# Ordered path: per-quad edge weights and one-hot matrices kept in one joint SBUF tile and one joint DRAM buffer, with new load and one-hot timing in the later layers

A Trainium2 kernel in Tile, reviewed for correctness before it was run.

## The reference

~~~python
import numpy as np
import jax
import jax.numpy as jnp
def _softmax(x, axis=-1):
    return jax.nn.softmax(x, axis=axis)
def _gelu(x):
    return jax.nn.gelu(x, approximate=True)
def _silu(x):
    return jax.nn.silu(x)
def _sigmoid(x):
    return jax.nn.sigmoid(x)
def _layernorm(x, axis=-1, eps=1e-05):
    m = jnp.mean(x, axis=axis, keepdims=True)
    v = jnp.var(x, axis=axis, keepdims=True)
    return (x - m) / jnp.sqrt(v + eps)
def _scatter_add(tgt, idx, src, axis=0):
    return tgt.at[idx].add(src)
def _segment_sum(src, seg, n):
    return jax.ops.segment_sum(src, seg, n)
kernel_name = 'mk_gnn_resnorm_d1_gnn_r16_c835c6'
def setup_inputs(seed: int=0):
    np.random.seed(seed)
    _w = jnp.asarray
    def _rec_inputs():
        import jax
        import jax.numpy as jnp
        _gk = jax.random.key(seed)
        x = -0.0006008 + 1.001 * jax.random.normal(jax.random.fold_in(_gk, 1), (6250, 256), jnp.float32)
        src = jax.random.randint(jax.random.fold_in(_gk, 2), (100000,), 0, 6250, jnp.int32)
        dst = jnp.minimum((6250 * jax.random.uniform(jax.random.fold_in(_gk, 3), (100000,)) ** 2.0).astype(jnp.int32), 99999)
        _o = jnp.argsort(dst, stable=True)
        src = src[_o]
        dst = dst[_o]
        edge_attr_32 = 0.000398968 + 1.00027 * jax.random.normal(jax.random.fold_in(_gk, 11), (100000, 32), jnp.float32)
        edge_type_3 = jax.random.randint(jax.random.fold_in(_gk, 13), (100000,), 0, 3, jnp.int32)
        return (x, src, dst, edge_attr_32, edge_type_3)
    x, src, dst, edge_attr_32, edge_type_3 = _rec_inputs()
    def _L0_gnn_setup():
        import jax, jax.numpy as jnp
        import numpy as np
        N_NODES = 625
        N_EDGES = 10000
        D = 256
        NUM_REL = 3
        NUM_DISTS = 32
        N_LAYERS = 3
        def _gcn_forward(x, edge_index, edge_type, edge_attr, weights, roots, biases, edge_w, edge_b):
            n = x.shape[0]
            src, dst = (edge_index[0], edge_index[1])
            ew = edge_attr @ edge_w + edge_b
            rel_masks = [(edge_type == i).astype(x.dtype) for i in range(NUM_REL)]
            inv_cnt = [1.0 / jnp.maximum(jax.ops.segment_sum(m, dst, num_segments=n), 1.0) for m in rel_masks]
            for l in range(N_LAYERS):
                residual = x
                msg = jax.nn.relu(x[src] * ew)
                out = jnp.zeros((n, D), dtype=x.dtype)
                for i in range(NUM_REL):
                    h = jax.ops.segment_sum(msg * rel_masks[i][:, None], dst, num_segments=n)
                    h = h * inv_cnt[i][:, None]
                    out = out + h @ weights[l, i]
                out = out + x @ roots[l] + biases[l]
                x = residual + jax.nn.relu(out)
            return x
        key = jax.random.key(seed)
        ks = jax.random.split(key, 12)
        s = 1.0 / np.sqrt(D)
        inp = {'x': jax.random.normal(ks[0], (N_NODES, D), dtype=jnp.float32), 'edge_index': jax.random.randint(ks[1], (2, N_EDGES), 0, N_NODES, dtype=jnp.int32), 'edge_type': jax.random.randint(ks[2], (N_EDGES,), 0, NUM_REL, dtype=jnp.int32), 'edge_attr': jax.random.normal(ks[3], (N_EDGES, NUM_DISTS), dtype=jnp.float32), 'weights': jax.random.normal(ks[4], (N_LAYERS, NUM_REL, D, D), dtype=jnp.float32) * s, 'roots': jax.random.normal(ks[5], (N_LAYERS, D, D), dtype=jnp.float32) * s, 'biases': jax.random.normal(ks[6], (N_LAYERS, D), dtype=jnp.float32) * 0.01, 'edge_w': jax.random.normal(ks[7], (NUM_DISTS, D), dtype=jnp.float32) * (1.0 / np.sqrt(NUM_DISTS)), 'edge_b': jax.random.normal(ks[8], (D,), dtype=jnp.float32) * 0.01}
        return inp
    _L0_gnn_all = _L0_gnn_setup()
    _L0_gnn_in = {k: v for k, v in _L0_gnn_all.items() if k in ('weights', 'roots', 'biases', 'edge_w', 'edge_b')}
    del _L0_gnn_all
    return {'x': x, 'src': src, 'dst': dst, 'edge_attr_32': edge_attr_32, 'edge_type_3': edge_type_3, 'L0_gnn_weights': _L0_gnn_in['weights'], 'L0_gnn_roots': _L0_gnn_in['roots'], 'L0_gnn_biases': _L0_gnn_in['biases'], 'L0_gnn_edge_w': _L0_gnn_in['edge_w'], 'L0_gnn_edge_b': _L0_gnn_in['edge_b']}
def reference(x, src, dst, edge_attr_32, edge_type_3, L0_gnn_weights, L0_gnn_roots, L0_gnn_biases, L0_gnn_edge_w, L0_gnn_edge_b):
    import jax
    import jax.numpy as jnp
    def _L0_gnn_ref(x, edge_index, edge_type, edge_attr, weights, roots, biases, edge_w, edge_b):
        import jax, jax.numpy as jnp
        import numpy as np
        N_NODES = 625
        N_EDGES = 10000
        D = 256
        NUM_REL = 3
        NUM_DISTS = 32
        N_LAYERS = 3
        def _gcn_forward(x, edge_index, edge_type, edge_attr, weights, roots, biases, edge_w, edge_b):
            n = x.shape[0]
            src, dst = (edge_index[0], edge_index[1])
            ew = edge_attr @ edge_w + edge_b
            rel_masks = [(edge_type == i).astype(x.dtype) for i in range(NUM_REL)]
            inv_cnt = [1.0 / jnp.maximum(jax.ops.segment_sum(m, dst, num_segments=n), 1.0) for m in rel_masks]
            for l in range(N_LAYERS):
                residual = x
                msg = jax.nn.relu(x[src] * ew)
                out = jnp.zeros((n, D), dtype=x.dtype)
                for i in range(NUM_REL):
                    h = jax.ops.segment_sum(msg * rel_masks[i][:, None], dst, num_segments=n)
                    h = h * inv_cnt[i][:, None]
                    out = out + h @ weights[l, i]
                out = out + x @ roots[l] + biases[l]
                x = residual + jax.nn.relu(out)
            return x
        return _gcn_forward(x, edge_index, edge_type, edge_attr, weights, roots, biases, edge_w, edge_b)
    edge_index = jnp.stack([src, dst])
    x = _layernorm(x + _L0_gnn_ref(x, edge_index, edge_type_3, edge_attr_32, L0_gnn_weights, L0_gnn_roots, L0_gnn_biases, L0_gnn_edge_w, L0_gnn_edge_b), axis=-1)
    return x
_drawn_inputs = setup_inputs
def setup_inputs(seed=0):
    import zlib
    import numpy as np
    out = dict(_drawn_inputs(seed))
    spreads = {}
    factors = {'L0_gnn_biases': 8.0, 'L0_gnn_edge_b': 8.0}
    for name, (base, spread) in spreads.items():
        noise = np.random.default_rng([zlib.crc32(name.encode()), seed]).standard_normal(out[name].shape)
        drawn = base * np.exp(spread * noise) if base else spread * noise
        out[name] = jnp.asarray(drawn.astype(out[name].dtype))
    for name, factor in factors.items():
        out[name] = (out[name] * factor).astype(out[name].dtype)
    return out
~~~

## The kernel before

This version passed the check below.

Parts that the change does not touch are left out, as marked.

~~~python
from contextlib import ExitStack
import concourse.bass as bass
import concourse.tile as tile
from concourse import mybir
from concourse.masks import make_identity
from concourse._compat import with_exitstack
F32 = mybir.dt.float32
BF = mybir.dt.bfloat16
I32 = mybir.dt.int32
AF = mybir.ActivationFunctionType
ALU = mybir.AluOpType
AX = mybir.AxisListType
PSUM = bass.MemoryType.PSUM
DRAM = bass.MemoryType.DRAM
EPS = 1e-5
def split_edges(n_edges):
    for p in range(128, 0, -1):
        if n_edges % p == 0:
            return p, n_edges // p
@with_exitstack
def general_path(
    ctx: ExitStack,
# ... lines 23 to 34 left out
):
    nc = tc.nc
    P = 128
    N, D = x.shape
    E, A = edge_attr.shape
    L, R = weights.shape[:2]
    NT = (N + P - 1) // P
    NP = NT * P
    K = R * NP
    HI = K // P
    NLAST = N - (NT - 1) * P
    EP, ET = split_edges(E)
    S = P - 1
    T = 4 * ((E // S + 1 + 3) // 4)
    ROWS = T * S + 1
    A1 = A + 1
    W = A + 3
    PAD = float(K + 1)
    DC = D // P
    NB = (R + 1) * DC
    const = ctx.enter_context(tc.tile_pool(name="const", bufs=1))
    dram = ctx.enter_context(tc.tile_pool(name="dram", bufs=1, space=DRAM))
    table = dram.tile([ROWS, W], F32, name="table")
    attr_t = dram.tile([A1, T * P], F32, name="attr_t")
    sums = dram.tile([K, D], F32, name="sums")
    x_mid = [dram.tile([N, D], F32, name=f"x_mid{l}") for l in range(L - 1)]
# ... lines 61 to 63 left out
    def after_all(ins, earlier):
        for e in earlier:
            tc.add_manual_dep(ins.ins, e.ins.name, mybir.DependencyInfo(
                mybir.DependencyClass.Sync, mybir.DependencyReason.DATA))
    ident = const.tile([P, P], F32, name="ident")
    make_identity(nc, ident)
    ident_b = const.tile([P, P], BF, name="ident_b")
    nc.vector.tensor_copy(ident_b, ident)
    iota_f = const.tile([P, P], F32, name="iota_f")
    nc.gpsimd.iota(iota_f, pattern=[[1, P]], base=0, channel_multiplier=0,
                   allow_small_or_imprecise_dtypes=True)
    rel = const.tile([P, P], F32, name="rel")
    nc.gpsimd.iota(rel, pattern=[[1, P]], base=0, channel_multiplier=-1,
                   allow_small_or_imprecise_dtypes=True)
    row_f = const.tile([P, 1], F32, name="row_f")
    nc.gpsimd.iota(row_f, pattern=[[1, 1]], base=0, channel_multiplier=1,
                   allow_small_or_imprecise_dtypes=True)
    before = const.tile([P, P], F32, name="before")
    nc.vector.tensor_scalar(before, rel, 0.0, None, op0=ALU.is_gt)
    after = const.tile([P, P], F32, name="after")
    nc.vector.tensor_scalar(after, rel, 0.0, None, op0=ALU.is_lt)
    shift = const.tile([P, P], F32, name="shift")
    nc.vector.tensor_scalar(shift, rel, 1.0, None, op0=ALU.is_equal)
    ones = const.tile([P, P], F32, name="ones")
    nc.vector.memset(ones, 1.0)
    b_sb = const.tile([1, L, D], F32, name="b_sb")
    nc.scalar.dma_start(b_sb, biases[None, :, :])
    ew_sb = const.tile([A1, D], F32, name="ew_sb")
    nc.scalar.dma_start(ew_sb[:A, :], edge_w)
    nc.scalar.dma_start(ew_sb[A:A1, :], edge_b[None, :])
    x0 = const.tile([P, NT, D], F32, name="x0")
# ... lines 95 to 99 left out
    inv = const.tile([P, HI], F32, name="inv")
    src_i = const.tile([P, T], I32, name="src_i")
    seg = const.tile([P, T], F32, name="seg")
    row_i = const.tile([P, T], I32, name="row_i")
    GA = 8
    with tc.tile_pool(name="keys", bufs=1) as keys, tc.tile_pool(name="hot", bufs=3) as hot, \
            tc.tile_pool(name="hist", bufs=1, space=PSUM) as hist_p:
        zero = keys.tile([P, 2048], F32, name="zero")
# ... lines 108 to 114 left out
        pad = keys.tile([P, W], F32, name="pad")
# ... lines 116 to 121 left out
        dst_i = keys.tile([EP, ET], I32, name="dst_i")
        nc.sync.dma_start(dst_i, dst.rearrange("(p t) -> p t", p=EP))
        typ_i = keys.tile([EP, ET], I32, name="typ_i")
        nc.sync.dma_start(typ_i, edge_type.rearrange("(p t) -> p t", p=EP))
        src_e = keys.tile([EP, ET], I32, name="src_e")
        nc.sync.dma_start(src_e, src.rearrange("(p t) -> p t", p=EP))
        lo_i = keys.tile([EP, ET], I32, name="lo_i")
        nc.vector.tensor_scalar(lo_i, dst_i, P - 1, None, op0=ALU.bitwise_and)
        hi_i = keys.tile([EP, ET], I32, name="hi_i")
        nc.vector.tensor_scalar(hi_i, dst_i, 7, None, op0=ALU.arith_shift_right)
        lo = keys.tile([EP, ET], BF, name="lo")
        nc.vector.tensor_copy(lo, lo_i)
        hi = keys.tile([EP, ET], BF, name="hi")
        nc.vector.scalar_tensor_tensor(hi, typ_i, float(NT), hi_i, op0=ALU.mult, op1=ALU.add)
        meta = keys.tile([EP, ET, 3], F32, name="meta")
        nc.vector.memset(meta[:, :, 0], 1.0)
        key = keys.tile([EP, ET], F32, name="key")
# ... lines 139 to 141 left out
        iota_b = keys.tile([P, HI if HI > P else P], BF, name="iota_b")
        nc.gpsimd.iota(iota_b, pattern=[[1, iota_b.shape[1]]], base=0, channel_multiplier=0,
                       allow_small_or_imprecise_dtypes=True)
        before_b = keys.tile([P, P], BF, name="before_b")
        nc.vector.tensor_copy(before_b, before)
        def one_hots(t0, g):
            oh_lo = hot.tile([EP, GA, P], BF, name="oh_lo")
            nc.vector.tensor_tensor(oh_lo[:, :g], iota_b[:EP, None, :P].to_broadcast([EP, g, P]),
                                    lo[:, t0:t0 + g, None].to_broadcast([EP, g, P]), op=ALU.is_equal)
            oh_hi = hot.tile([EP, GA, HI], BF, name="oh_hi")
# ... lines 152 to 154 left out
        count_p = hist_p.tile([P, HI], F32, name="count_p")
# ... lines 156 to 161 left out
        count = keys.tile([P, HI], F32, name="count")
        nc.vector.tensor_copy(count, count_p)
        least1 = keys.tile([P, HI], F32, name="least1")
        nc.vector.tensor_scalar(least1, count, 1.0, None, op0=ALU.max)
        nc.vector.reciprocal(inv, least1)
        run_a = keys.tile([P, HI], F32, name="run_a")
        run_b = keys.tile([P, HI], F32, name="run_b")
# ... lines 169 to 175 left out
        first_p = hist_p.tile([P, HI], F32, name="first_p")
        nc.tensor.matmul(first_p, before, count, start=True, stop=False)
        nc.tensor.matmul(first_p, ones, cur, start=False, stop=True)
        first = keys.tile([P, HI], F32, name="first")
        nc.vector.tensor_copy(first, first_p)
        used_p = hist_p.tile([P, HI], F32, name="used_p")
        nc.tensor.matmul(used_p, ident, first, start=True, stop=False, skip_group_check=True)
        place = keys.tile([EP, ET], F32, name="place")
        puts = []
        place_i = keys.tile([EP, ET], I32, name="place_i")
        with tc.tile_pool(name="rank", bufs=3) as rank, \
                tc.tile_pool(name="rank_p", bufs=2, space=PSUM) as rank_p:
            for t0 in range(0, ET, GA):
                g = min(GA, ET - t0)
                rec = rank.tile([EP, GA, W], F32, name="rec", bufs=4)
# ... lines 191 to 194 left out
                for h0 in range(0, g, 4):
                    h = min(4, g - h0)
                    row_p = rank_p.tile([P, 4, P], F32, name="row_p")
# ... lines 198 to 201 left out
                    lo_t = rank.tile([P, 4, P], F32, name="lo_t")
                    nc.vector.tensor_scalar(lo_t[:, :h, :EP], row_p[:, :h, :EP], row_f, None,
                                            op0=ALU.is_equal)
                    same = rank.tile([EP, 4, P], BF, name="same")
# ... lines 206 to 210 left out
                    for i0 in range(0, h, 2):
                        n = min(2, h - i0)
                        at_p = rank_p.tile([EP, 2, HI], F32, name="at_p")
                        for i in range(i0, i0 + n):
                            used = rank.tile([P, HI], F32, name="used", bufs=4)
# ... lines 216 to 223 left out
                        mine = rank.tile([EP, 2, HI], F32, name="mine")
# ... lines 225 to 235 left out
    with tc.tile_pool(name="prep1", bufs=1) as prep1, tc.tile_pool(name="prep", bufs=3) as prep, \
            tc.tile_pool(name="prep_p", bufs=2, space=PSUM) as prep_p:
        key1 = prep1.tile([P, T], F32, name="key1")
        for t0 in range(0, T, GA):
            g = min(GA, T - t0)
            rec = prep.tile([P, GA, W], F32, name="rec_s")
# ... lines 242 to 246 left out
            turned = prep.tile([A1, GA, P], F32, name="turned")
            for h0 in range(0, g, 4):
                h = min(4, g - h0)
                turn_p = prep_p.tile([A1, 4, P], F32, name="turn_p")
# ... lines 251 to 255 left out
        begins = prep1.tile([P, T, 2], F32, name="begins")
        for c0 in range(0, T, 512):
            c1 = min(T, c0 + 512)
            prev_p = prep_p.tile([P, 512], F32, name="prev_p")
# ... lines 260 to 262 left out
            seg_p = prep_p.tile([P, 512], F32, name="prev_p")
# ... lines 264 to 266 left out
        nowhere = prep1.tile([P, 1], F32, name="nowhere")
        nc.vector.tensor_scalar(nowhere, row_f, PAD, None, op0=ALU.add)
        minus = prep1.tile([P, 1], F32, name="minus")
        nc.vector.tensor_scalar(minus, nowhere, 1.0, -1.0, op0=ALU.add, op1=ALU.mult)
        done = prep1.tile([P, 1], F32, name="done")
        nc.vector.tensor_scalar(done, row_f, 0.0, None, op0=ALU.is_gt)
        for c0 in range(0, T, 200):
            c1 = min(T, c0 + 200)
            to_p = prep_p.tile([P, 200, 2], F32, name="to_p")
            for t0 in range(c0, c1, 4):
                h = min(4, c1 - t0)
                oh = prep.tile([P, 4, P], F32, name="oh_seg")
# ... lines 279 to 283 left out
            to = prep.tile([P, 200, 2], F32, name="to")
            nc.vector.tensor_copy(to[:, :c1 - c0], to_p[:, :c1 - c0])
            row_s = prep.tile([P, 200], F32, name="row_s")
# ... lines 287 to 290 left out
    state = ctx.enter_context(tc.tile_pool(name="state", bufs=1))
    x_sb = state.tile([P, NT, D], F32, name="x_sb")
    edge = ctx.enter_context(tc.tile_pool(name="edge", bufs=3))
    wpool = ctx.enter_context(tc.tile_pool(name="wpool", bufs=1))
    node = ctx.enter_context(tc.tile_pool(name="node", bufs=1))
    eps = const.tile([P, 1], F32, name="eps")
    nc.vector.memset(eps, EPS)
    def edge_phase(l, x_rows, readers):
        with tc.tile_pool(name=f"edge_p{l}", bufs=3, space=PSUM) as edge_p:
            last, puts = None, []
            for t0 in range(0, T, 2):
                if t0 % GA == 0:
                    g = min(GA, T - t0)
                    at = edge.tile([A1, GA, P], F32, name="at", bufs=2)
                    nc.sync.dma_start(at[:, :g, :].rearrange("a g p -> a (g p)"),
                                      attr_t[:, t0 * P:(t0 + g) * P])
                xs = edge.tile([P, 2, D], F32, name="xs", bufs=2)
                ew_p = edge_p.tile([P, 2, D], F32, name="ew_p")
# ... lines 309 to 314 left out
                oh = edge.tile([P, 2, P], F32, name="oh")
                nc.vector.tensor_tensor(oh, iota_f[:, None, :].to_broadcast([P, 2, P]),
                                        seg[:, t0:t0 + 2, None].to_broadcast([P, 2, P]), op=ALU.is_equal)
                prod = edge.tile([P, 2, D], F32, name="prod", bufs=2)
                nc.vector.tensor_mul(prod, ew_p, xs)
                msg = edge.tile([P, 2, D], F32, name="msg", bufs=2)
                nc.scalar.activation(msg, prod, AF.Relu)
                sum_p = edge_p.tile([P, 2, D], F32, name="sum_p")
# ... lines 323 to 329 left out
                res = edge.tile([P, 2, D], F32, name="res", bufs=2)
# ... lines 331 to 340 left out
    def load_weights(l):
        w_sb = wpool.tile([P, NB, D], F32, name="w_sb")
# ... lines 343 to 345 left out
    def node_phase(l, w_sb, x_in, x_out, puts):
        loads = []
        rows = sums.rearrange("(r c p) d -> c p r d", r=R, p=P)
        with tc.tile_pool(name=f"node_p{l}", bufs=2, space=PSUM) as node_p:
            for c in range(NT):
                n = P if c < NT - 1 else NLAST
                h = node.tile([P, R, D], F32, name="h", bufs=2)
                loads.append(nc.sync.dma_start(h, rows[c]))
                after_all(loads[-1], puts)
                hs = node.tile([P, R, D], F32, name="hs")
                nc.vector.tensor_mul(hs, h, inv[:, c::NT, None].to_broadcast([P, R, D]))
                t_p = node_p.tile([P, NB, P], F32, name="t_p")
# ... lines 358 to 361 left out
                t_s = node.tile([P, NB, P], F32, name="t_s")
                nc.scalar.activation(t_s[:, :NB // 2], t_p[:, :NB // 2], AF.Copy)
                nc.vector.tensor_copy(t_s[:, NB // 2:], t_p[:, NB // 2:])
                o_p = node_p.tile([P, D], F32, name="o_p")
# ... lines 366 to 373 left out
                y = node.tile([P, D], F32, name="y")
                nc.vector.tensor_add(y, x_sb[:, c, :], x0[:, c, :])
                stats = node.tile([P, nc.vector.BN_STATS_DIM], F32, name="stats")
                nc.vector.bn_stats(stats, y)
                mv = node.tile([P, nc.vector.BN_AGGR_DIM], F32, name="mv")
                nc.vector.bn_aggr(mv, stats)
                std = node.tile([P, 1], F32, name="std")
                nc.scalar.activation(std, mv[:, 1:2], AF.Sqrt, bias=eps)
                rstd = node.tile([P, 1], F32, name="rstd")
                nc.vector.reciprocal(rstd, std)
                o_s = node.tile([P, D], F32, name="o_s", bufs=2)
# ... lines 385 to 393 left out
def ordered_path(ctx, tc, x, attr_laid, A, weights, roots, biases, edge_w, edge_b, out, src, src_i, seg, place_i, consts, x_root,
                 first_rows, nodes, meta, flag, keep, filled, ready_ats):
    nc = tc.nc
    P = 128
    N, D = x.shape
    E = src.shape[0]
    L, R = weights.shape[:2]
    NT = (N + P - 1) // P
    T = (E + P - 1) // P
    T -= T % -2
    U = T // 2
    assert OCT * A == P
    DC = D // P
    WK = R * WIN
    AHEAD = 10
    Z, last = zone_of(N, E), last_pairs(N, E)
    ZU = first_zone(N, E)
# ... lines 411 to 423 left out
    dram = ctx.enter_context(tc.tile_pool(name="dram_o", bufs=1, space=DRAM))
    x_mid = [dram.tile([N + P, D], F32, name=f"x_mid{l}") for l in range(L - 1)]
    ew_all = [dram.tile([P, 4 * D], F32, name=f"ew_all{q}") for q in range(-(-U // 2))]
    oh_all = [dram.tile([P, 4 * WK], BF, name=f"oh_all{q}") for q in range(-(-U // 2))]
    table = dram.tile([(classes + 2 * Z) * P, D + 2], F32, name="zone_table")
    big = ctx.enter_context(tc.tile_pool(name="big", bufs=1, reuse_waits="tile"))
    only = ExitStack()
    early_pool = only.enter_context(tc.tile_pool(name="first", bufs=1, side="right"))
    ew_sb, bias, seed = staged(x_root)
    blank = early_pool.tile([P, D + 2], F32, name="blank")
    x_all = big.tile([P, NT, D], F32, name="x_all")
    acc = big.tile([P, DC + 1, R, ASIDE + 2 * P + WIN], F32, name="acc")
    inv = big.tile([P, NT, R], F32, name="inv")
    zero, eps, full_ones = filled
    def zero_acc(n0, n1):
        nc.scalar.activation(acc[:, :, :, n0:n1], zero[:, :, None, None].to_broadcast([P, DC + 1, R, n1 - n0]), AF.Copy)
    zero_acc(P, 3 * P)
    zero_at = {0: (3 * P, 4 * P), 2: (ASIDE, ASIDE + P), 4: (ASIDE + P, ASIDE + 2 * P + WIN), 6: (4 * P, 5 * P),
# ... lines 442 to 446 left out
    src_r = big.tile(list(src_i.shape), I32, name="src_r")
    src_e = big.tile([P, 2 * EARLY], I32, name="src_e")
    came = big.tile([P, 2 * EARLY, P], F32, name="came")
    came_i = came.bitcast(I32)
    edge = ctx.enter_context(tc.tile_pool(name="edge", bufs=2))
    all_rows = big.tile([P, ROWS, 2, 2, D + 1], F32, name="xs")
    nc.gpsimd.memset(all_rows.rearrange("p n k i d -> p (n k i) d")[:, :, D:], 1.0)
    rooms = [all_rows[:, n] for n in range(ROWS)]
    wpool = ctx.enter_context(tc.tile_pool(name="wpool", bufs=1))
    o_pool = ctx.enter_context(tc.tile_pool(name="o_p", bufs=1, space=PSUM))
    r_pool = ctx.enter_context(tc.tile_pool(name="r_p", bufs=1, space=PSUM))
# ... lines 458 to 464 left out
    def load_root(l):
        r_sb = wpool.tile([P, DC, D], F32, name="r_sb")
        nc.sync.dma_start(r_sb, roots[l].rearrange("(c p) e -> p c e", p=P))
        b_sb = wpool.tile([P, D], F32, name="b_sb")
        nc.sync.dma_start(b_sb, biases[l:l + 1, :].to_broadcast([P, D]))
        return r_sb, b_sb
    def load_at(g):
        if g in ready_ats:
            return ready_ats.pop(g)
        at = early_pool.tile([P, GROUP // 2, P], F32, name="at", bufs=2)
        nc.sync.dma_start(at.rearrange("p q e -> p (q e)"), attr_laid[g])
        return at
    def load_one_at(q):
        at = early_pool.tile([P, P], F32, name="at_q", bufs=2)
# ... lines 479 to 482 left out
    slot_i = early_pool.tile([P, zt], I32, name="slot_i")
    class_f = early_pool.tile([P, zt], F32, name="class_f")
    rank = early_pool.tile([P, zt], BF, name="rank")
    aside = early_pool.tile([P, 3 * SETTLE], F32, name="aside")
    slot_f = early_pool.tile([P, 3 * SETTLE], F32, name="slot_f")
    over_f = early_pool.tile([P, 3 * SETTLE], F32, name="over_f")
    iota_c = early_pool.tile([P, classes], BF, name="iota_c")
    before = early_pool.tile([P, P], BF, name="before")
    total = early_pool.tile([P, 4, classes], BF, name="total")
# ... lines 492 to 520 left out
    def sort_hot(g):
        hots[g] = early_pool.tile([P, 3, classes], BF, name="sort_hot")
# ... lines 523 to 526 left out
    def sort_count(g):
        n, t = len(tiles_in(g)), 3 * g
        seats[g] = o_pool.tile([P, 2, D], F32, name="o_p")
# ... lines 530 to 545 left out
    def sort_end():
        most_p = o_pool.tile([P, 2, D], F32, name="o_p")
        crowd = early_pool.tile([P, 3], F32, name="crowd")
# ... lines 549 to 589 left out
    def find_step(it):
# ... lines 591 to 597 left out
        elif 12 <= k < 12 + 2 * EARLY:
            find_came(k - 12)
    late_pool = ident_b = None
    def open_late():
        nonlocal late_pool, ident_b
        only.close()
        late_pool = ctx.enter_context(tc.tile_pool(name="late", bufs=1, side="right", reuse_waits="tile"))
        ident_b = late_pool.tile([P, P], BF, name="ident_b")
        nc.vector.tensor_copy(ident_b, ident)
    def layer(l, r_sb, b_sb, ats, early, ready, pools):
        h_pool = pools.enter_context(tc.tile_pool(name="h_p", bufs=2, space=PSUM))
        ew_pool = pools.enter_context(tc.tile_pool(name="ew_p", bufs=OCT // 2, space=PSUM))
        share = 2 if l > 0 else 1
        order, starts, moved, _, _ = schedule(N, E, share, l)
        steps = len(order)
        fetched = [u for u in order if u < ZU]
        nth = {u: g for g, u in enumerate(fetched)}
        soon = min(SOON, steps - starts[0] - 5, *(steps - starts[c] - 2 * paces(c, NT) - 1 for c in range(2, NT)))
# ... lines 616 to 620 left out
        w_sb = wpool.tile([P, R * DC, D], F32, name="w_sb")
        CH = DC + 1 if l == 0 else DC
        xs, ew_ps, ohs, h_ps, h_ss, o_ps, rs = {}, {}, {}, {}, {}, {}, {}
        x0s, mvs, oh_bs, t_ss, places = {}, {}, {}, {}, []
        r_next, ats_next, early_next = (None, None), {}, {}
        at_qs, wide = {}, {}
        seen, h_bank, hot, waiting, summed = [0], {}, {}, [], {}
        (ew_ss, oh_ls, zone), ready_next = ready, ({}, {}, {})
        def first_of(p, n):
            return p == 0 or order[p - 1] // n != order[p] // n
        def opens(u):
            p = order.index(u)
            return p == 0 or span_of[order[p - 1]] != span_of[u]
        def closes(u):
            p = order.index(u)
            return p == steps - 1 or span_of[order[p + 1]] != span_of[u]
        def gather(u):
            if u >= ZU:
                return
            p = order.index(u)
            if p < (EARLY if l else FIRST):
                xs[u // 2] = early[u // 2]
            else:
                if first_of(p, 2):
                    wide[u // 2] = room(rooms)
                    xs[u // 2] = wide[u // 2][:, :, :, :D]
# ... lines 647 to 651 left out
        def behind(got, u, i):
            tc.add_manual_dep(got.ins, summed[u, i].ins.name, mybir.DependencyInfo(
# ... lines 654 to 656 left out
        def scatter():
            if waiting:
                there, q, k, i = waiting.pop(0)
                t = 4 * q + 2 * k + i
                assert it_is[0] > 1 + sort_at[min(settled(t // 3), len(sort_at) - 1) - 1] and it_is[0] > SORT_AT + CLEARS * CLEAR_EVERY
                put = nc.gpsimd.indirect_dma_start(
                    out=table[:, :], out_offset=bass.IndirectOffsetOnAxis(ap=slot_i[:, t:t + 1], axis=0),
                    in_=there[:, k, i, :], in_offset=None)
                tc.declare_no_dep(put.ins, group="zone", reason="each edge has a row of its own")
                tc.add_to_no_dep_group("zone", put.ins)
        def pairs_of(q):
            return range((tiles_of(q) + 1) // 2)
        def tiles_of(q):
            return lots[q - ZU // 2][2] if 2 * q >= ZU else 2 * min(2, U - 2 * q)
        def rows_of(u, i):
            return xs[u // 2][:, u % 2, i, :]
        def load_ew(q, into=None):
            if q in ew_ss:
                return
            if 2 * q >= ZU:
                there = zone[q] = late_pool.tile([P, 2, 2, D + 2], F32, name="zone", bufs=2)
                xs[q] = there[:, :, :, :D]
                r, b, n = lots[q - ZU // 2]
                t = r * NT + b
                nc.sync.dma_start(there.rearrange("p k i w -> p (k i) w")[:, :n],
                                  table[t * P:(t + n) * P, :].rearrange("(t p) w -> p t w", p=P))
                return
            n = len(pairs_of(q))
            into = ew_ss if into is None else into
            into[q] = late_pool.tile([P, 2, 2, D], F32, name="ew_s", bufs=3)
            nc.sync.dma_start(into[q][:, :n].rearrange("p k i d -> p (k i d)"), ew_all[q][:, :n * 2 * D])
        def load_oh(q, into=None):
            if q in oh_ls:
                return
            n = tiles_of(q)
            into = oh_ls if into is None else into
            into[q] = late_pool.tile([P, 4, WK], BF, name="oh_l", bufs=3)
            nc.sync.dma_start(into[q][:, :n].rearrange("p t w -> p (t w)"), oh_all[q][:, :n * WK])
        def keep_ew(q):
            n = len(pairs_of(q))
            if 2 * q < Z:
                there = early_pool.tile([P, 2, 2, D + 2], F32, name="keep", bufs=KEEP)
                nc.scalar.activation(there[:, :, :, :D], ew_ps[q], AF.Copy)
                nc.vector.tensor_copy(there[:, :, :, D:], meta[:, 4 * q:4 * q + 4, :].rearrange("p (k i) w -> p k i w", k=2))
                waiting.extend((there, q, k, i) for k in range(2) for i in range(2))
                return
            ew_s = early_pool.tile([P, 2, 2, D + 2], F32, name="keep", bufs=KEEP).rearrange("p k i w -> p (k i w)")
            ew_s = ew_s[:, :4 * D].rearrange("p (k i d) -> p k i d", k=2, i=2)
            nc.scalar.activation(ew_s[:, :n], ew_ps[q][:, :n], AF.Copy)
            nc.sync.dma_start(ew_all[q][:, :n * 2 * D], ew_s[:, :n].rearrange("p k i d -> p (k i d)"))
        def seed_ew(q):
            n = len(pairs_of(q))
            ew_ps[q] = ew_pool.tile([P, 2, 2, D], F32, name="ew_p")
            if 2 * q >= ZU:
                row_in = zone[q].bitcast(BF).rearrange("p k i w -> p (k i) w")
                for i in range(tiles_of(q)):
                    nc.tensor.matmul(ew_ps[q][:, 0].rearrange("p i d -> p (i d)")[:, i * P:(i + 1) * P],
                                     row_in[:, i, 2 * D + 3:2 * D + 4].to_broadcast([P, P]), ident_b,
                                     start=(i == 0), stop=(i == tiles_of(q) - 1), skip_group_check=True)
                return
            if l > 0:
                nc.scalar.activation(ew_ps[q][:, :n], ew_ss[q][:, :n], AF.Copy)
                return
            if len(ew_ps) > OCT // 2:
                nc.scalar.activation(ew_ps[q][:, :n], seed[:, None, None, :].to_broadcast([P, n, 2, D]), AF.Copy)
        def choose(q):
            n = tiles_of(q)
            hot[q] = late_pool.tile([P, 4, P], F32, name="hot", bufs=2)
            nc.vector.tensor_scalar(hot[q][:, :n].rearrange("p i e -> p (i e)"),
                                    ew_ps[q][:, 0].rearrange("p i d -> p (i d)")[:, :n * P],
                                    node_i[:, 0:1], None, op0=ALU.is_equal)
        def expand(q):
            _, b, n = lots[q - ZU // 2]
            for i in range(n):
                nc.tensor.matmul(ew_ps[q][:, i // 2, i % 2, :], hot[q][:, i, :], x_all[:, b + i, :],
                                 start=(i % 2 == 0), stop=(i % 2 == 1 or i == n - 1), skip_group_check=True)
        def make_ew(q):
            n = len(pairs_of(q))
# ... lines 735 to 737 left out
            for k in range(max(0, min(n, OCT - done))):
                nc.tensor.matmul(ew_ps[q][:, k].rearrange("p i d -> p (i d)"), full_ones[:PARTS, :],
                                 bias.rearrange("p i d -> p (i d)"), start=True, stop=False)
            for k in range(n):
                half = slice(k * 2 * A, (k + 1) * 2 * A)
                nc.tensor.matmul(ew_ps[q][:, k].rearrange("p i d -> p (i d)"), at[half, :],
                                 ew_sb[half].rearrange("p i d -> p (i d)"), start=False, stop=True,
                                 skip_group_check=done + k >= OCT)
        def gather_early(p):
            u = order[p]
            if first_of(p, 2):
                early_next[u // 2] = room(rooms)[:, :, :, :D]
            gather_pair(nc, early_next[u // 2], x_mid[l][:N, :], src_e, u, order[0], hold=hold_early)
        def complete(q):
            for k in pairs_of(q):
                rest = (r_pool if k else o_pool).tile([P, 2, D], F32, name="r_p" if k else "o_p")
# ... lines 754 to 757 left out
        def weigh(q, pairs=None):
            pairs = pairs_of(q) if pairs is None else pairs
            n = 1 if tiles_of(q) == 1 else 2
            there = xs[q][:, pairs.start:pairs.stop, :n]
            nc.vector.tensor_mul(there, ew_ps[q][:, pairs.start:pairs.stop, :n], there)
            nc.scalar.activation(there, there, AF.Relu)
        def weigh_last(q, k):
            for i in range(2):
                there = xs[q][:, k, i, :]
                nc.vector.tensor_mul(there, ew_ps[q][:, k, i, :], there)
                nc.scalar.activation(there, there, AF.Relu)
        def one_hot(q):
            hots_of = edge.tile([P, 4, P], F32, name="oh", bufs=3)
            n = tiles_of(q)
            ohs[q] = hots_of if q in zone else hots_of[:, :, :WK]
            if q in oh_ls:
                nc.scalar.activation(ohs[q][:, :n], oh_ls[q][:, :n], AF.Copy)
                return
            for i in reversed(range(n)):
# ... lines 777 to 779 left out
            if l == 0:
                oh_bs[q] = early_pool.tile([P, 4, WK], BF, name="oh_b", bufs=3)
                nc.scalar.activation(oh_bs[q][:, :n], ohs[q][:, :n], AF.Copy)
                if 2 * q >= Z:
                    nc.sync.dma_start(oh_all[q][:, :n * WK], oh_bs[q][:, :n].rearrange("p t w -> p (t w)"))
        def wide_of(span):
            return P if span[0] >= ZU else WK
        def reduce(u):
            span = span_of[u]
# ... lines 789 to 791 left out
            if first:
                h_bank[bank] = h_pool.tile([P, 4 * P], F32, name="h_p")
            if opens(u):
                h_ps[span] = h_bank[bank][:, part * D:] if share > 1 else h_bank[bank]
            h_p = h_ps[span]
            n = min(2, tiles_of(u // 2))
            if turned(span, last):
                for i in range(n):
# ... lines 800 to 806 left out
                    if l == 0:
                        summed[u, i] = nc.tensor.matmul(h_p[:w, D:D + 1], oh_bs[u // 2][:, t, :], full_ones[:, 0:1],
                                         start=False, stop=(i == n - 1 and closes(u)), skip_group_check=True)
                return
            for i in range(n):
                for d in range(CH):
                    summed[u, i] = nc.tensor.matmul(h_p[:, d * w:(d + 1) * w],
                                     rows_of(u, i)[:, d * P:(d + 1) * P] if d < DC else full_ones,
                                     (ohs if d < DC else oh_bs)[u // 2][:, u % 2 * 2 + i, :],
                                     start=(i == 0 and d == 0 and first), stop=(i == n - 1 and closes(u)), skip_group_check=True)
        def take(span):
            n = D + 1 if l == 0 else D
            w = wide_of(span)
            h_ss[span] = edge.tile([P, D + 1], F32, name="h_s", bufs=4)
# ... lines 821 to 852 left out
        def root_turn(c):
            rs[c] = r_pool.tile([P, 2, DC * P], F32, name="r_p")
            for d in range(DC):
                nc.tensor.transpose(rs[c][:, 0, d * P:(d + 1) * P], x_all[:, c, d * P:(d + 1) * P], ident)
        def root_turned(c):
            t_ss[c] = edge.tile([P, DC, P], F32, name="t_s", bufs=1)
# ... lines 859 to 866 left out
        def node_mul(c, part):
            n = min(P, N - c * P)
            slot = slot_of(c)
            o_p = o_ps[c, part] = (r_pool if part == 1 and c == 1 else o_pool).tile(
# ... lines 871 to 891 left out
        def node_end(c, part):
# ... lines 893 to 907 left out
            stats = edge.tile([P, nc.vector.BN_STATS_DIM], F32, name="stats")
            nc.vector.bn_stats(stats[:n], x_all[:n, c, :])
            mv = mvs[c] = edge.tile([P, nc.vector.BN_AGGR_DIM + 1], F32, name="mv")
# ... lines 911 to 921 left out
        def load_x0(c):
            n = min(P, N - c * P)
            x0s[c] = edge.tile([P, D], F32, name="x0", bufs=2)
# ... lines 925 to 940 left out
        if l > 0:
            for p, u in enumerate(order):
                if u >= ZU:
                    _, b, n = lots[u // 2 - ZU // 2]
                    assert all(p - WEIGH - 1 < starts[c] for c in range(b, b + n)), (u, p)
        x_at = {(5 * c - 16 if c else -4): c for c in range(0, NT - 1, 6)}
        given_at = {}
        if l == L - 1:
            used = {c: s + 1 for s, c in root_at.items()}
            used[1] = max(used[1], EARLY + 1)
            for p, u in enumerate(order):
                if u >= ZU:
                    _, b, n = lots[u // 2 - ZU // 2]
                    used.update((c, max(used[c], p - WEIGH)) for c in range(b, b + n))
            for c in turns_of:
# ... lines 956 to 958 left out
        for it in range(-11, max(starts) + 8):
# ... lines 960 to 966 left out
            if l > 0 and pair(LOAD_OH) is not None and first_of(it + LOAD_OH, 2) and pair(LOAD_OH) < ZU:
                load_oh(pair(LOAD_OH) // 2)
            if l > 0 and pair(LOAD_EW) is not None and first_of(it + LOAD_EW, 2):
                load_ew(pair(LOAD_EW) // 2)
            if l == 0 and pair(7) is not None and pair(7) < order[0] and first_of(it + 7, 2):
                at_qs[pair(7) // 2] = load_one_at(pair(7) // 2)
            if l == 0 and pair(AHEAD) is not None and pair(AHEAD) >= order[0] and pair(AHEAD) // GROUP not in ats:
                ats[pair(AHEAD) // GROUP] = load_at(pair(AHEAD) // GROUP)
            if l == 0 and it == 17:
# ... lines 976 to 989 left out
            if l < L - 1 and it == max(max(root_at) + 8, steps - 40):
                r_next = load_root(l + 1)
            if pair(0) is not None:
                reduce(pair(0))
            if l < L - 1 and it == steps:
                if l == 0:
                    open_late()
                for q in dict.fromkeys(u // 2 for u in order_of(N, E, l + 1)[:2 * READY]):
                    load_ew(q, ready_next[0])
                    load_oh(q, ready_next[1])
            if pair(AHEAD) is not None:
                gather(pair(AHEAD))
            for span in take_at.get(it, ()):
                take(span)
            if pair(WEIGH + 2) is not None and first_of(it + WEIGH + 2, 2):
                if l == 0:
                    make_ew(pair(WEIGH + 2) // 2)
            if pair(WEIGH + 1) is not None and first_of(it + WEIGH + 1, 2) and pair(WEIGH + 1) >= ZU:
                expand(pair(WEIGH + 1) // 2)
            for span in turn_at.get(it, ()):
# ... lines 1010 to 1025 left out
            for span in add_at.get(it, ()):
                add(span)
            if pair(WEIGH) is not None and first_of(it + WEIGH, 2):
                if pair(WEIGH) // 2 != order[-1] // 2:
                    weigh(pair(WEIGH) // 2)
            if pair(WEIGH) is not None and pair(WEIGH) // 2 == order[-1] // 2:
                k = pair(WEIGH) % 2
                if pair(WEIGH) == order[-1]:
                    weigh_last(pair(WEIGH) // 2, k)
                else:
                    weigh(pair(WEIGH) // 2, range(k, k + 1))
            if l > 0 and it + WEIGH + 2 < EARLY and pair(WEIGH + 2) is not None and first_of(it + WEIGH + 2, 2):
                complete(pair(WEIGH + 2) // 2)
            if l == 0 and pair(WEIGH + 1) is not None and first_of(it + WEIGH + 1, 2):
                keep_ew(pair(WEIGH + 1) // 2)
            if pair(WEIGH + 3) is not None and first_of(it + WEIGH + 3, 2):
                seed_ew(pair(WEIGH + 3) // 2)
            if pair(WEIGH + 2) is not None and first_of(it + WEIGH + 2, 2) and pair(WEIGH + 2) >= ZU:
                choose(pair(WEIGH + 2) // 2)
            if it in root_at:
# ... lines 1046 to 1060 left out
            if pair(2) is not None and first_of(it + 2, 2) and pair(2) // 2 != order[-1] // 2:
                one_hot(pair(2) // 2)
            if pair(3) is not None and first_of(it + 3, 2) and pair(3) // 2 == order[-1] // 2:
                one_hot(pair(3) // 2)
        assert not waiting
        return (*r_next, ats_next, early_next, ready_next)
    with tc.manual_schedule():
        state = (*load_root(0), {}, first_rows, ({}, {}, {}))
# ... lines 1069 to 1071 left out
WIN = 40
GAP = 8
RING = 1024
ASIDE = RING + WIN
ROOTS = 21
GROUP = 8
ROWS = 8
OCT = 4
PARTS = 3
FIRST = 6
EARLY = 8
LEAD = 10
HEAD = 2
READY = 2
LOAD_EW = 10
LOAD_OH = 6
SOON = 3
KEEP = 3
CLEARS = 21
CLEAR_EVERY = 5
FIND_AT = 240
FIND_EVERY = 2
SORT_AT = 4
SORT_EVERY = 6
ZONE_AT = 114
ZONE_SPACE = 7.1
MIDDLE_AT = 12
LOT_AT = 8
LOT_SPACE = 6.0
LOT_MORE = 0.035
QUICK = 5
STAGED = 4
LOT = 4
FILLED = 32
SETTLE = 4
WEIGH = 2
ASTRAY = 1024
def zone_of(N, E):
    P = 128
    U = -(-E // (2 * P))
# ... lines 1112 to 1116 left out
def last_pairs(N, E):
    P = 128
    return -(-int(E * (P / N) ** 0.5 + ASTRAY / 2) // (4 * P)) * 2
def first_pairs(N, E):
    P = 128
# ... lines 1122 to 1127 left out
def zone_pairs(N, E):
    ZU = first_zone(N, E)
    return [(ZU + 2 * j, ZU + 2 * j + (n + 1) // 2) for j, (_, _, n) in enumerate(lots_of(N))]
def places_of(N, E):
    K = first_pairs(N, E)
# ... lines 1133 to 1135 left out
def spans_of(N, E):
    P = 128
    U = -(-E // (2 * P))
    K = first_pairs(N, E)
    Z = zone_of(N, E)
# ... lines 1141 to 1160 left out
def order_of(N, E, l):
    U = -(-E // 256)
    K = first_pairs(N, E)
    Z = zone_of(N, E)
# ... lines 1165 to 1215 left out
def schedule(N, E, share, l):
    P = 128
    U = -(-E // (2 * P))
    NT = -(-N // P)
    K = first_pairs(N, E)
# ... lines 1221 to 1262 left out
def staged(x_root):
    D = x_root.shape[2]
# ... lines 1265 to 1279 left out
def kernel_body(ctx, tc, x, src, dst, edge_attr, edge_type, weights, roots, biases, edge_w,
                            edge_b, attr_laid, src_laid, dst_laid, type_laid, out):
    nc = tc.nc
    P = 128
    N, D = x.shape
    E = src.shape[0]
    NT = (N + P - 1) // P
    TC = src_laid.shape[1]
    T = (E + P - 1) // P
    T -= T % -2
    U = T // 2
    assert 3 * WIN <= P
    K = schedule(N, E, 1, 0)[0][0]
    keep = ctx.enter_context(tc.tile_pool(name="keep", bufs=1))
    ident = keep.tile([P, P], F32, name="ident_o")
    make_identity(nc, ident)
    ones = keep.tile([1, P], F32, name="ones_o")
    nc.vector.memset(ones, 1.0)
    filled = []
    for name, width, value, kind in (("zero_o", 1, 0.0, F32), ("eps", 1, EPS, F32), ("full_ones", P, 1.0, BF)):
        filled.append(keep.tile([P, width], kind, name=name))
        nc.vector.memset(filled[-1], value)
    iota_w = keep.tile([P, 4, P // 4 + GAP], F32, name="iota_w")
    nc.gpsimd.iota(iota_w, pattern=[[P // 4, 4], [1, P // 4 + GAP]], base=0, channel_multiplier=0,
                   allow_small_or_imprecise_dtypes=True)
    node_i = keep.tile([P, 1], F32, name="node_i")
    nc.gpsimd.iota(node_i, pattern=[[0, 1]], base=0, channel_multiplier=1, allow_small_or_imprecise_dtypes=True)
    src_i = keep.tile([P, TC], I32, name="src_io")
    seg = keep.tile([P, TC], F32, name="seg_o")
    src_f = keep.tile([P, 2 * FIRST], I32, name="src_f")
    place_i = keep.tile([1, U], I32, name="place_i")
    flag = keep.tile([1, 1], I32, name="flag")
    meta = keep.tile([P, 2 * zone_of(N, E), 2], F32, name="meta")
    next_i = keep.tile([P, 1], F32, name="next_i")
    nc.vector.tensor_scalar(next_i, node_i, float(P), None, op0=ALU.add)
    x_root = keep.tile([P, ROOTS, D], F32, name="x_root")
    with tc.tile_pool(name="look", bufs=1) as look, tc.tile_pool(name="look_p", bufs=2, space=PSUM) as look_p, \
# ... lines 1317 to 1319 left out
        dst_raw = look.tile([P, TC], I32, name="dst_raw")
        nc.scalar.dma_start(dst_raw, dst_laid)
        typ_raw = look.tile([P, TC], I32, name="typ_raw")
# ... lines 1323 to 1329 left out
        A = edge_w.shape[0]
# ... lines 1331 to 1334 left out
        limits = look.tile([1, 2, U], F32, name="limits")
        nc.gpsimd.iota(limits, pattern=[[2 * ASTRAY, 2], [2 * P, U]], base=-ASTRAY, channel_multiplier=0,
                       allow_small_or_imprecise_dtypes=True)
        ends = look.tile([P, 4], F32, name="ends")
        nc.vector.memset(ends, 0.0)
        base_i = look.tile([1, U + 1], I32, name="base_i")
# ... lines 1341 to 1349 left out
        dst_t = look.tile([P, TC], F32, name="dst_t")
        nc.vector.tensor_copy(dst_t, dst_raw)
        base = look.tile([1, U], F32, name="base")
        nc.vector.tensor_scalar(base, dst_t[0:1, 0:2 * U:2], float(N - 1), 0.0, op0=ALU.min, op1=ALU.max)
        base_g = look.tile([1, U], F32, name="base_g")
# ... lines 1355 to 1371 left out
        base_p = look_p.tile([P, 512], F32, name="base_p", bufs=1)
# ... lines 1373 to 1375 left out
        astray = look.tile([1, 1], F32, name="astray")
        nc.vector.tensor_reduce(astray, limits, AX.XY, ALU.max)
        off = look.tile([P, TC], F32, name="off")
# ... lines 1379 to 1388 left out
        beyond = look.tile([P, 1], F32, name="beyond")
# ... lines 1390 to 1392 left out
        tail = look.tile([P, 1], F32, name="tail")
# ... lines 1394 to 1396 left out
        beyond_p = look_p.tile([1, P], F32, name="beyond_p", bufs=1)
        nc.tensor.transpose(beyond_p, beyond, ident)
        worst = look.tile([1, 1], F32, name="worst")
# ... lines 1400 to 1402 left out
        left = look.tile([P, D], F32, name="left")
        is_row = look.tile([P, PARTS], F32, name="is_row")
        part = look.tile([P, D], BF, name="part")
        rows_of = look.tile([P, D], F32, name="rows_of")
# ... lines 1407 to 1418 left out
        typ_t = look.tile([P, TC], F32, name="typ_t")
        nc.vector.tensor_copy(typ_t, typ_raw)
        nc.vector.tensor_copy(base_i[:, :U], base_g)
        ring_i = look.tile([1, U + 1], I32, name="ring_i")
        nc.vector.tensor_scalar(ring_i, base_i, RING - 1, None, op0=ALU.bitwise_and)
        ring = look.tile([1, U + 1], F32, name="ring")
# ... lines 1425 to 1436 left out
_INS = ['x', 'src', 'dst', 'edge_attr_32', 'edge_type_3', 'L0_gnn_weights', 'L0_gnn_roots',
        'L0_gnn_biases', 'L0_gnn_edge_w', 'L0_gnn_edge_b']
def laid_out(inputs):
    import numpy as _np
    P = 128
    attr = _np.asarray(inputs["edge_attr_32"])
    E, A = attr.shape
    U = -(-E // (2 * P))
    G = -(-U // GROUP)
# ... lines 1446 to 1454 left out
def kernel(**inputs):
# ... lines 1456 to 1462 left out
    for name in _INS:
        a = _np.ascontiguousarray(inputs[name])
        arrays[f"in_{name}_dram"] = a
        args.append(nc.dram_tensor(f"in_{name}_dram", a.shape, _mybir.dt.from_np(a.dtype),
                                   kind="ExternalInput").ap())
    for name, a in laid_out(inputs).items():
        arrays[f"in_{name}_dram"] = a
        args.append(nc.dram_tensor(f"in_{name}_dram", a.shape, _mybir.dt.from_np(a.dtype),
                                   kind="ExternalInput").ap())
    shape = tuple(inputs["x"].shape)
    args.append(nc.dram_tensor("out_0_dram", shape, _mybir.dt.float32, kind="ExternalOutput").ap())
# ... lines 1474 to 1478 left out
~~~

## The change

Layer 0 computes edge weights and bf16 destination one-hots that layers 1 and 2 read back. The change stores both in one tile per group of two pairs, with the weights first and the one-hots behind them as a bf16 view. One DMA then writes both out and one DMA reads both in, where two of each were needed before. In the later layers the joint load is issued eight steps ahead and the one-hot is expanded three steps ahead, so that three buffers still suffice.

~~~diff
--- before.py
+++ after.py
@@ -422,10 +422,10 @@
             reach.append((0, RING - 1))
     ident, ones, iota_w = consts
     dram = ctx.enter_context(tc.tile_pool(name="dram_o", bufs=1, space=DRAM))
     x_mid = [dram.tile([N + P, D], F32, name=f"x_mid{l}") for l in range(L - 1)]
-    ew_all = [dram.tile([P, 4 * D], F32, name=f"ew_all{q}") for q in range(-(-U // 2))]
-    oh_all = [dram.tile([P, 4 * WK], BF, name=f"oh_all{q}") for q in range(-(-U // 2))]
+    OH = 2 * WK
+    kept_all = [dram.tile([P, 4 * D + OH], F32, name=f"kept{q}") for q in range(-(-U // 2))]
     table = dram.tile([(classes + 2 * Z) * P, D + 2], F32, name="zone_table")
     big = ctx.enter_context(tc.tile_pool(name="big", bufs=1, reuse_waits="tile"))
     only = ExitStack()
     early_pool = only.enter_context(tc.tile_pool(name="first", bufs=1, side="right"))
@@ -625,8 +625,9 @@
         r_next, ats_next, early_next = (None, None), {}, {}
         at_qs, wide = {}, {}
         seen, h_bank, hot, waiting, summed = [0], {}, {}, [], {}
         (ew_ss, oh_ls, zone), ready_next = ready, ({}, {}, {})
+        kept = {}
         def first_of(p, n):
             return p == 0 or order[p - 1] // n != order[p] // n
         def opens(u):
             p = order.index(u)
@@ -669,9 +670,12 @@
         def tiles_of(q):
             return lots[q - ZU // 2][2] if 2 * q >= ZU else 2 * min(2, U - 2 * q)
         def rows_of(u, i):
             return xs[u // 2][:, u % 2, i, :]
-        def load_ew(q, into=None):
+        def parts_kept(there, n):
+            ew = there[:, :2 * n * D].rearrange("p (k i d) -> p k i d", i=2, d=D)
+            return ew, there[:, 2 * n * D:2 * n * D + n * WK].bitcast(BF).rearrange("p (t w) -> p t w", w=WK)
+        def load_kept(q, ew_into=None, oh_into=None):
             if q in ew_ss:
                 return
             if 2 * q >= ZU:
                 there = zone[q] = late_pool.tile([P, 2, 2, D + 2], F32, name="zone", bufs=2)
@@ -681,30 +685,24 @@
                 nc.sync.dma_start(there.rearrange("p k i w -> p (k i) w")[:, :n],
                                   table[t * P:(t + n) * P, :].rearrange("(t p) w -> p t w", p=P))
                 return
             n = len(pairs_of(q))
-            into = ew_ss if into is None else into
-            into[q] = late_pool.tile([P, 2, 2, D], F32, name="ew_s", bufs=3)
-            nc.sync.dma_start(into[q][:, :n].rearrange("p k i d -> p (k i d)"), ew_all[q][:, :n * 2 * D])
-        def load_oh(q, into=None):
-            if q in oh_ls:
-                return
-            n = tiles_of(q)
-            into = oh_ls if into is None else into
-            into[q] = late_pool.tile([P, 4, WK], BF, name="oh_l", bufs=3)
-            nc.sync.dma_start(into[q][:, :n].rearrange("p t w -> p (t w)"), oh_all[q][:, :n * WK])
+            there = late_pool.tile([P, 4 * D + OH], F32, name="kept", bufs=3)
+            width = 2 * n * D + n * WK
+            nc.sync.dma_start(there[:, :width], kept_all[q][:, :width])
+            (ew_ss if ew_into is None else ew_into)[q], (oh_ls if oh_into is None else oh_into)[q] = parts_kept(there, n)
         def keep_ew(q):
             n = len(pairs_of(q))
+            kept[q] = early_pool.tile([P, 4 * (D + 2) + OH], F32, name="keep", bufs=KEEP)
             if 2 * q < Z:
-                there = early_pool.tile([P, 2, 2, D + 2], F32, name="keep", bufs=KEEP)
+                there = kept[q][:, :4 * (D + 2)].rearrange("p (k i w) -> p k i w", k=2, i=2)
                 nc.scalar.activation(there[:, :, :, :D], ew_ps[q], AF.Copy)
                 nc.vector.tensor_copy(there[:, :, :, D:], meta[:, 4 * q:4 * q + 4, :].rearrange("p (k i) w -> p k i w", k=2))
                 waiting.extend((there, q, k, i) for k in range(2) for i in range(2))
+                oh_bs[q] = kept[q][:, 4 * (D + 2):].bitcast(BF).rearrange("p (t w) -> p t w", w=WK)
                 return
-            ew_s = early_pool.tile([P, 2, 2, D + 2], F32, name="keep", bufs=KEEP).rearrange("p k i w -> p (k i w)")
-            ew_s = ew_s[:, :4 * D].rearrange("p (k i d) -> p k i d", k=2, i=2)
-            nc.scalar.activation(ew_s[:, :n], ew_ps[q][:, :n], AF.Copy)
-            nc.sync.dma_start(ew_all[q][:, :n * 2 * D], ew_s[:, :n].rearrange("p k i d -> p (k i d)"))
+            ew_s, oh_bs[q] = parts_kept(kept[q], n)
+            nc.scalar.activation(ew_s, ew_ps[q][:, :n], AF.Copy)
         def seed_ew(q):
             n = len(pairs_of(q))
             ew_ps[q] = ew_pool.tile([P, 2, 2, D], F32, name="ew_p")
             if 2 * q >= ZU:
@@ -714,9 +712,9 @@
                                      row_in[:, i, 2 * D + 3:2 * D + 4].to_broadcast([P, P]), ident_b,
                                      start=(i == 0), stop=(i == tiles_of(q) - 1), skip_group_check=True)
                 return
             if l > 0:
-                nc.scalar.activation(ew_ps[q][:, :n], ew_ss[q][:, :n], AF.Copy)
+                nc.scalar.activation(ew_ps[q][:, :n], ew_ss[q], AF.Copy)
                 return
             if len(ew_ps) > OCT // 2:
                 nc.scalar.activation(ew_ps[q][:, :n], seed[:, None, None, :].to_broadcast([P, n, 2, D]), AF.Copy)
         def choose(q):
@@ -777,12 +775,12 @@
                 at = zone[q][:, i // 2, i % 2, D:D + 1] if q in zone else seg[:, 4 * q + i:4 * q + i + 1]
                 nc.vector.tensor_scalar(hots_of[:, i, :].rearrange("p (a b) -> p a b", a=4), iota_w[:, :, :P // 4], at, None,
                                         op0=ALU.is_equal)
             if l == 0:
-                oh_bs[q] = early_pool.tile([P, 4, WK], BF, name="oh_b", bufs=3)
                 nc.scalar.activation(oh_bs[q][:, :n], ohs[q][:, :n], AF.Copy)
                 if 2 * q >= Z:
-                    nc.sync.dma_start(oh_all[q][:, :n * WK], oh_bs[q][:, :n].rearrange("p t w -> p (t w)"))
+                    width = n * D + n * WK // 2
+                    nc.sync.dma_start(kept_all[q][:, :width], kept[q][:, :width])
         def wide_of(span):
             return P if span[0] >= ZU else WK
         def reduce(u):
             span = span_of[u]
@@ -963,12 +961,12 @@
             if l < L - 1 and 0 <= it + soon - steps < EARLY:
                 gather_early(it + soon - steps)
             if l == 0:
                 find_step(it)
-            if l > 0 and pair(LOAD_OH) is not None and first_of(it + LOAD_OH, 2) and pair(LOAD_OH) < ZU:
-                load_oh(pair(LOAD_OH) // 2)
-            if l > 0 and pair(LOAD_EW) is not None and first_of(it + LOAD_EW, 2):
-                load_ew(pair(LOAD_EW) // 2)
+            if l > 0 and pair(LOAD_KEPT) is not None and first_of(it + LOAD_KEPT, 2) and pair(LOAD_KEPT) < ZU:
+                load_kept(pair(LOAD_KEPT) // 2)
+            if l > 0 and pair(LOAD_LOT) is not None and first_of(it + LOAD_LOT, 2) and pair(LOAD_LOT) >= ZU:
+                load_kept(pair(LOAD_LOT) // 2)
             if l == 0 and pair(7) is not None and pair(7) < order[0] and first_of(it + 7, 2):
                 at_qs[pair(7) // 2] = load_one_at(pair(7) // 2)
             if l == 0 and pair(AHEAD) is not None and pair(AHEAD) >= order[0] and pair(AHEAD) // GROUP not in ats:
                 ats[pair(AHEAD) // GROUP] = load_at(pair(AHEAD) // GROUP)
@@ -994,10 +992,9 @@
             if l < L - 1 and it == steps:
                 if l == 0:
                     open_late()
                 for q in dict.fromkeys(u // 2 for u in order_of(N, E, l + 1)[:2 * READY]):
-                    load_ew(q, ready_next[0])
-                    load_oh(q, ready_next[1])
+                    load_kept(q, ready_next[0], ready_next[1])
             if pair(AHEAD) is not None:
                 gather(pair(AHEAD))
             for span in take_at.get(it, ()):
                 take(span)
@@ -1057,11 +1054,11 @@
             if it - 1 in over_at and l == L - 1:
                 deviate(over_at[it - 1])
             if it - 3 in over_at and l == L - 1:
                 norm(over_at[it - 3])
-            if pair(2) is not None and first_of(it + 2, 2) and pair(2) // 2 != order[-1] // 2:
+            if pair(2) is not None and first_of(it + 2, 2) and l == 0 and pair(2) // 2 != order[-1] // 2:
                 one_hot(pair(2) // 2)
-            if pair(3) is not None and first_of(it + 3, 2) and pair(3) // 2 == order[-1] // 2:
+            if pair(3) is not None and first_of(it + 3, 2) and (l > 0 or pair(3) // 2 == order[-1] // 2):
                 one_hot(pair(3) // 2)
         assert not waiting
         return (*r_next, ats_next, early_next, ready_next)
     with tc.manual_schedule():
@@ -1082,10 +1079,10 @@
 EARLY = 8
 LEAD = 10
 HEAD = 2
 READY = 2
-LOAD_EW = 10
-LOAD_OH = 6
+LOAD_LOT = 10
+LOAD_KEPT = 8
 SOON = 3
 KEEP = 3
 CLEARS = 21
 CLEAR_EVERY = 5
~~~

## The check

The check is the build for the chip, then a run in the instruction-level simulator with its race detector on. The run must end, and the outputs must be finite and agree with the reference within bounds. The ways it can end:

A. it passes
B. a data race: two accesses to the same memory (SBUF, PSUM or DRAM) that nothing orders, a PSUM bank conflict among them
C. a semaphore race: a wait that different increments can meet, or an increment or clear that is not ordered with a wait and can change what the wait sees
D. deadlock or hang: instructions wait on each other for ever, whether the build finds the cycle, the simulator stops, or the run times out
E. NaN or inf turns up in an output or on the way
F. wrong values: finite, but they differ from the reference by more than the check allows
G. a read of memory that was never written or still holds another tile's data, or an access out of bounds
H. the build refuses the kernel: no space, an operand or instruction that the hardware rules do not allow, or a check of the builder such as low-precision accumulation
I. the chip stops the program with an error

## The review, before the run

**Layout.** D=256, R=3 and WIN=40 give WK=120 and OH=240 fp32 columns, which is 480 bf16, or 4×120.
- `parts_kept` takes `2*n*D` columns of weights and `n*WK` fp32 columns of one-hots for n pairs, which is 2n tiles of WK bf16.
- `load_kept` moves `2*n*D + n*WK`. `one_hot` stores `n*D + n*WK // 2`, with n counted in tiles, which is the same width.
- U=391, so q=195 has one pair. Both widths are 632 and both parts are fully written, so nothing unwritten is stored or read.
- In the zone branch the one-hot starts at column 1032, behind the 4×258 rows that are scattered. The two regions are disjoint.

**Definition before use in layer 0.** `oh_bs[q]` is now set in `keep_ew`, at `pair(WEIGH + 1)`, which is three steps before the group. `one_hot` writes it two steps before. For the last group both run in the same trip, and `keep_ew` stands earlier in the loop body. The joint store is issued after both ACT writes.

**"keep" slots, KEEP=3.** Let p be a group's first step. The tile now lives from p-3 until `reduce` at p+1. The third following group starts at p+5 or later, even with q=195 among them. Its `keep_ew` is therefore at p+2 or later, after that `reduce` in program order. The `scatter` deadline is unchanged.

**"kept" slots in the late pool, 3 buffers.** This place deserves the least trust.
- The load is at p-8, the reads are `seed_ew` at p-5 and `one_hot` at p-3, and the load comes first within a trip.
- Reuse by the third following group needs p'-8 > p-3, so p'-p ≥ 6, if the load is to stand after the read that frees its slot. Three two-step groups give exactly 6.
- A one-step group (q=195) among the three, with no lot between, would give 5. The load would then stand before the read that frees its slot.
- The old weight tile had the same bound: load at p-10, last read at p-5, so p'-p ≥ 6. That version passed with the same order.
- Leaving the one-hot at p-2 would have broken this. The new `(l > 0 or ...)` condition moves it.
- Lots use no kept slot and only widen the spacing.

**"oh" slots, 3 buffers.** In later layers the tile is written at p-3 and read until p+1. With two-step groups reuse comes at p+3. A two-step group followed by two one-step groups gives reuse at p+1, after that trip's `reduce`. An all-one-step sequence gives p, again after `reduce`.

**Lots.** `LOAD_LOT = 10` keeps the old lead for zone tiles. The earlier one-hot at p-3 still follows the load at p-10.

**Ready groups.** At the end of layer 0, `load_kept(q, ready_next[0], ready_next[1])` fills both dicts. At the end of layer 1, `if q in ew_ss` returns, as the old code did for both parts. Layer 2 then loads its first group at it=-8, before the seed at -5.

**Ordering.** The DRAM buffers are pool tiles, so store and load are tracked. PE reads of the one-hot view, the store DMA and the scatters all count as accessors of the joint tile before its reuse. If every wait points to an earlier instruction, the sync queue cannot close a cycle.

**Space.** The early pool held 3×(4128+960) bytes per partition and now holds 3×5088. The late pool held 3×(4096+960) and now holds 3×5056. The totals are equal.

**Operands.** A bf16 bitcast of an fp32 tile already fed a matmul (`zone[q].bitcast(BF)`). The new views bitcast a slice with a contiguous last dimension and even offsets. The values and dtypes entering the matmuls are unchanged.

What remains is a hidden use of a removed name, or a builder limit on bitcasting slices.

A 88%, B 2%, C 1%, D 4%, E 0.5%, F 1%, G 1.5%, H 2%, I 0%.

Forecast: A

## The result

The version passed the check. It also gave the right result on a Trainium2 chip.

## Why

**Three "kept" buffers in the later layers.** Of the places counted here, this one has the least slack. For a group whose first step is p, `LOAD_KEPT = 8` puts the load at trip p-8. `seed_ew` reads the weights at p-5, and `one_hot` reads the bf16 part at p-3.

The third following group takes the same slot. With two-step groups it starts at p+6, so its load is issued at p-2, one trip after the last read. In code order the reader, `nc.scalar.activation(ohs[q][:, :n], oh_ls[q][:, :n], AF.Copy)`, comes first, and the load that needs the slot comes second. The wait points backwards.

Two small slips would have turned it round. Neither was run.
- With `one_hot` left at `pair(2)` for the later layers, the read of p falls in trip p-2. In that trip the load stands earlier in the loop body, so the load would need a slot that a later instruction still has to read.
- With the joint load at the old weight lead of 10, the third group's load falls at p-4, before the read at p-3.

The change moves both: `LOAD_KEPT = 8`, and `(l > 0 or pair(3) // 2 == order[-1] // 2)`.

**A one-pair group.** U is 391, so q=195 holds one pair. If it stands among three groups with no lot between, the spacing is 5, and the load stands before the read that frees its slot. The old weight tile had the same minimum of 6 for the load to stand after the read: load at p-10, read at p-5, three buffers. `order_of` and `schedule` are not in the diff, and the earlier version passed with the same order.

**"keep" slots in layer 0.** `keep_ew` takes the tile at p-3, and `reduce` reads the one-hot part through p+1. The third following group takes its slot at p+2 or later. The tile is held at least as long as either old tile was, yet `KEEP = 3` still covers it; in the zone branch the scatters keep their old deadline.

**Definition of `oh_bs[q]`.** It is now set in `keep_ew`. That runs one trip before `one_hot`, and earlier in the same trip for the last group, because the `keep_ew` call stands above it in the loop body.

**Widths.** The store counts tiles: `n * D + n * WK // 2`. The load counts pairs: `2 * n * D + n * WK`. Both give 1264 columns for a full group and 632 for q=195. `parts_kept` places the one-hots right behind the n weights in both directions, so no unwritten column is stored or read. A fixed one-hot offset of `4 * D` on only one side would have broken q=195 (not run).

In the zone branch the one-hots start at column 4·(D+2), past the meta columns that the scatter sends out.

**Ready groups.** At the end of layer 0, `load_kept(q, ready_next[0], ready_next[1])` fills both dictionaries together. The single guard `if q in ew_ss` is enough because the two parts are always loaded together.

**Numbers.** The weights stay fp32, and the one-hots are 0 or 1, exact in bf16. No arithmetic changed; what changed is where the bytes lie and when they are moved and expanded.

**Not settled.** The bodies of `order_of` and `schedule` are left out, so the true spacing beside q=195 is not shown. The lines that choose between the general and the ordered path are left out too, so that the run took the ordered path is an inference from the sorted `dst` and is not shown. No run with another lead or fewer buffers is shown, so the margins are counted, not measured.

## On a chip

This version also gave the right result on a Trainium2 chip, so what stays open is other timings and the gain in speed, for which nothing is shown. The joint buffer is written by one DMA and read back by another, and the Trainium skill's page "DMA: Bandwidth & Descriptors" says that sharing a queue or engine does not order two such DMAs; only waiting for the first one's full completion count does. That Tile inserts this wait for the DRAM pool tiles rests on the code and on the passes, not on a printed instruction stream.

## The review in hindsight

The forecast was right. The deciding step was the slot count for the "kept" tile: "Reuse by the third following group needs p'-8 > p-3, so p'-p ≥ 6", followed by the remark that the old weight tile had "the same bound". That carried the unseen order over from a version known to pass, so the left-out schedule did not have to be guessed. The review also saw that the moved one-hot and the new lead belong together: "Leaving the one-hot at p-2 would have broken this."

The width check counted tiles on the store side and pairs on the load side, and it tested the single short group, q=195, where a mismatch would have shown.

One real gap is that the review never said it took the ordered path to be the one executed, although the lines that choose are left out. Its remaining doubts, a leftover use of a removed name and a builder limit on bitcasting a slice, are closed by the pass as far as the executed code goes.

## What to carry to other kernels

When two buffers are merged into one tile, its life runs from the earliest write or load to the latest read of either part, so recount slots with the longest lead and the last reader, and check which of the two stands first within a trip. If the schedule cannot be seen, compare the new minimum spacing with that of the passing version. Check store and load widths with real numbers for the short last group, especially where one side counts tiles and the other pairs.
